# A change to a kernel

A Trainium2 kernel in raw Bass. Each change is traced through the code before it is run; then its result is given, and at the end why.

## The inputs

From the reference program:

~~~python
kernel_name = 'mk_hybrid_d1_jaxref_r8_9f4598'
~~~

The reference program's inputs, by name, type and shape:

~~~text
L0_attn_a_x: float32 [8, 512, 128]
L0_attn_a_W_attn: float32 [128, 384]
L0_attn_a_b_attn: float32 [384]
L0_attn_a_W_proj: float32 [128, 128]
L0_attn_a_b_proj: float32 [128]
L0_attn_b_WQ: float32 [128, 128]
L0_attn_b_WK: float32 [128, 128]
L0_attn_b_WV: float32 [128, 128]
L0_ffn_expert_sel: float32 [64, 128]
L0_ffn_keys: float32 [64, 128, 128]
L0_ffn_values: float32 [64, 128, 128]
~~~

## The kernel

This version passes the check below. Parts that the changes do not touch are left out, as marked.

~~~python
from contextlib import ExitStack
from collections import deque
from itertools import count, zip_longest
import concourse.bass as bass
from concourse import mybir
F32 = mybir.dt.float32
BF16 = mybir.dt.bfloat16
I32 = mybir.dt.int32
U32 = mybir.dt.uint32
ALU = mybir.AluOpType
ACT = mybir.ActivationFunctionType
AX = mybir.AxisListType
ENG = mybir.EngineType
P = 128
B, T, C = 8, 512, 128
TT = T // P
NT = B * TT
NH, HD = 16, 8
NP = NH // 2
NE, TOPK = 64, 4
ROWS = B * T * TOPK
HALF = B // 2
PAGES = 128
assert PAGES * P >= ROWS // 2 + NE * (P - 1)
G = 4
U = 6
GROUPS = PAGES // G
STEPS = GROUPS + 2
AHEAD = 5
FILLS = 16
COMBINE_AT = (12, 19, 26, 33)
MAGIC = 12582912.0
ROOT_BITS = float(0x5F3759DF)
ROOT_STEPS = 3
EPS = 1e-5
SCALE_A = float(HD) ** -0.5
SCALE_B = float(C) ** -0.5
NEG = -1e30
JOBS = [
    (0, 1, "XT", 2), (0, 4, "Q", 2),
    (1, 0, "MROW1", 0), (1, 2, "K", 2), (1, 4, "RK", -2),
    (2, 1, "Y0", -1), (2, 3, "Y1", -1),
    (3, 0, "Y2", -1), (3, 2, "Y3", -1), (3, 4, "YT", -1),
    (4, 1, "PJ", -1), (4, 4, "TB", -2), (5, 0, "MROW0", 1),
    (5, 1, "V", 1),
    (6, 4, "NT", -1), (7, 1, "LG", -1),
]
SLOT_US = 0.8
FIRST_IT, LAST_IT = -3, B + 2
def there_is(name, b):
    return 0 <= b < B and (name != "TB" or b % HALF == HALF - 1)
def job_numbers():
    n, out = 0, {}
    for it in range(FIRST_IT, LAST_IT + 1):
        for _, _, name, off in JOBS:
            if there_is(name, it + off):
                out[name, it + off] = n
                n += 1
    return out
BJOBS = [(1, "S01", 0), (3, "S23", 0), (5, "NT", -1), (6, "LG", -1), (7, "P01", 0), (1, "P23", 0), (3, "XT", 1), (5, "O", 0),
         (6, "Q", 1), (7, "K", 1), (1, "RK", -1), (3, "V", 1), (5, "VO", 1), (6, "TB", -1)]
LAST_IT_B = B + 1
WIN = 192
OUTSIDE = T - WIN
PLACES = 14
BESIDE = {(0, 1): {-1: (10,) + 8 * (1,) + 5 * (0,), 0: PLACES * (1,), 1: 2 * (1,) + 12 * (0,)},
          (1, 0): {6: (0, 0, 0, 0, 0, 0, 1, 1, 1, 1, 1, 1, 1, 0), 7: (1, 0, 1, 1, 0, 1, 1, 1, 1, 0, 1, 0, 1, 0),
                   8: (1, 1, 1, 1, 1, 1, 0, 1, 0, 1, 1, 1, 0, 1)}}
def steps_beside(it, place):
    out = []
    for part, table in BESIDE.items():
        before = sum(n for i in table for p, n in enumerate(table[i]) if (i, p) < (it, place))
        if it in table:
            out += [part + (s,) for s in range(before, min(STEPS, before + table[it][place]))]
    return out
def e_depth(layer, half):
    return 1 if (layer, half) in BESIDE else 2
def bank_numbers():
    n, out = [0] * 8, {}
    for it in range(-1, LAST_IT_B + 1):
        for bank, name, off in BJOBS:
            if there_is(name, it + off):
                out[name, it + off] = bank, n[bank]
                n[bank] += 1
    return out
QK_UNITS = [(1, ((3, 0),)), (0, ((3, 0),)), (1, ((2, 0), (0, 384))), (0, ((2, 0), (0, 384)))]
MASKED = [(384, 512), (384, 512), (256, 512), (256, 512)]
KQ_UNITS = [(0, ((0, 0),)), (1, ((0, 0),)), (0, ((1, 0), (3, 384))), (1, ((1, 0), (3, 384)))]
PROB_AT = (0, 1024, 512, 1536, 2048)
def group_number(layer, half, s):
    return GROUPS * (2 * layer + half) + s
def uses(n, u):
    return (n - u + U - 1) // U
def sent_count(layer, b):
    return 256 * (HALF // 2 * layer + b % HALF // 2 + 1)
def early_steps(it, k):
    j = 8 * (it - B) + k - 3
    return [s for s in (2 * j, 2 * j + 1) if 0 <= s < STEPS]
def e_bank(first, layer, half, n):
    return first + (n % 2 if e_depth(layer, half) == 2 else 0)
def slots():
    for it in range(FIRST_IT, LAST_IT + 1):
        for k in range(8):
            yield it, k
def build(nc, x_d, w_d, bcol_d, wproj_d, bproj_d, trig_row_d, trig_col_d, wqkv_b_d, esel_d, keys_d, values_d, out_d):
    job = job_numbers()
    bjob = bank_numbers()
    with ExitStack() as ctx:
        def sb(name, shape, dt=F32):
            return ctx.enter_context(nc.sbuf_tensor(name, shape, dt))
        def sem(name):
            return ctx.enter_context(nc.semaphore(name))
        qd = nc.dram_tensor("q_parts", [2, NH, 64, T], BF16).ap()
        kd = nc.dram_tensor("k_parts", [2, NH, 64, T], BF16).ap()
        md = nc.dram_tensor("max_rows", [4, 32, T], BF16).ap()
        sorted_d = [nc.dram_tensor(f"sorted_rows{h}", [PAGES * P, C], F32).ap() for h in range(2)]
        result_d = [[nc.dram_tensor(f"result_rows{l}_{h}", [PAGES * P, C], F32).ap() for h in range(2)] for l in range(2)]
# ... lines 118 to 153 left out
        xn0 = sb("xn0", [P, TT, C])
        xn1 = sb("xn1", [P, 2, TT, C])
        st0 = sb("st0", [P, TT, 6])
        mv0 = sb("mv0", [P, TT, 2])
# ... lines 158 to 205 left out
        owner4 = sb("owner_parts", [P, HALF])
        owner4b = sb("owner_wrap", [P, HALF])
        owner = sb("page_owner", [P, 1])
        page_no = sb("page_no", [P, 1])
        ones_f = sb("ones_f", [P, NE])
        rpos = sb("rank_pos", [P, TT, NE])
        prods = [v.rearrange("p (t s e) -> p t s e", t=TT, s=TOPK)
                 for v in (ropea[:, :, :].rearrange("p a n -> p (a n)"), ytwo[:, :, :].rearrange("p a n -> p (a n)"))]
        destf = sb("dest_f", [P, TT * TOPK])
        dest = sb("dest", [P, NT * TOPK], I32)
        tile_e = sb("tile_experts", [1, 2 * PAGES], I32)
        ytf = yts[:, :, :, :].rearrange("p b g n -> p (b g) n")
        yg_far = sb("y_gathered_far", [P, TT, TOPK * C])
        yg_near = vaug[:, :, :, :, :].rearrange("p b t h d -> p b t (h d)")
        yg = (yg_near[:, 0], yg_near[:, 1], yg_far[:, :, :])
# ... lines 221 to 233 left out
        ps = ctx.enter_context(nc.psum_tensor("ps", [P, 8, 512], F32))
# ... lines 235 to 262 left out
        s1_free = sem("s1_free")
        mrow_seq = sem("mrow_seq")
        mrow_out = [sem(f"mrow_out{i}") for i in range(2)]
        mrow_landed = [sem(f"mrow_landed{i}") for i in range(4)]
        s2_ready = sem("s2_ready")
        exp_done = sem("exp_done")
        sel_done = sem("sel_done")
        pv_done = sem("pv_done")
        pv_evac = sem("pv_evac")
        yrc_done = sem("yrc_done")
        top_seq = sem("top_seq")
        oh_done = sem("oh_done")
        pos_seq = sem("pos_seq")
        prod_done = sem("prod_done")
        dest_seq = sem("dest_seq")
        sent = [[sem(f"sent{h}_{i}") for i in range(2)] for h in range(2)]
        zeros_made = sem("zeros_made")
        filled = [sem(f"rows_filled{h}") for h in range(2)]
        done_out = sem("done_out")
        bank_ready = [sem(f"bank_ready{i}") for i in range(8)]
        bank_free = [sem(f"bank_free{i}") for i in range(8)]
        own_seq = sem("own_seq")
        band_made = sem("band_made")
        rested = sem("rested")
        ew_in = sem("expert_weights_in")
        x_in = [sem(f"x_in{i}") for i in range(U)]
        t1_ready, t1_done = sem("t1_ready"), sem("t1_done")
        h_ready, h_done = sem("h_ready"), sem("h_done")
        ktile_done = sem("ktile_done")
        y_ready, y_done = sem("y_ready"), sem("y_done")
        y_sent = [sem(f"y_sent{i}") for i in range(U)]
        yg_in = [sem(f"yg_in{i}") for i in range(3)]
        combined = sem("combined")
        ln2 = sem("ln2")
        ln3 = sem("ln3")
        rstd2 = sem("rstd2")
        rstd3 = sem("rstd3")
        root_seq = sem("root_seq")
        strip_seq = sem("strip_seq")
        sum_seq = sem("sum_seq")
        nrow_done = sem("nrow_done")
        expb_done = sem("expb_done")
        rinv_done = sem("rinv_done")
        NCONST = 10
        NCONSTV = 7
        NPOS = 16
        BANDS = 6
        def scatter_chunk(it, k):
            return (it - 2, k - 5) if k >= 5 else (it - 3, k + 3)
        def evacuated(name, b):
            bank, n = bjob[name, b]
            return bank_free[bank], n + 1
        def apart(layer, expert_step):
            table = BESIDE.get((layer, 1 - layer), {})
            for s in range(sum(sum(places) for places in table.values()), STEPS):
                expert_step(layer, 1 - layer, s)
        def table_made(layer, half):
            b = HALF * half + HALF - 1
            return evacuated("TB", b) if layer else (misc_free, job["TB", b] + 1)
        def column_of(engine, half, page):
            at = PAGES * half + page
            return nc.values_load_multi_w_load_instructions(tile_e[0:1, at:at + G], (engine,), min_val=0, max_val=C * (NE - 1),
                                  skip_runtime_bounds_check_because="the page table holds columns of experts")[1]
        block = ctx.enter_context(nc.Block())
        @block.sync
        def _(sp):
# ... lines 329 to 348 left out
                def write(part, q_rows, k_rows):
                    for d, n, rows in ((qd, 0, q_rows), (kd, 1, k_rows)):
                        for gi in rows:
                            sp.dma_start(d[par, :, 8 * gi:8 * gi + 8, :], part[:, n, :]).then_inc(parts_out, 16)
# ... lines 353 to 358 left out
            def load_parts(g):
                b, hf, s = g // 2, g % 2, g % 4
                sp.wait_ge(parts_out, 192 * (b + 1))
                sp.wait_ge(rows_init, 160)
                if g >= 4:
                    sp.wait_ge(s2_ready, 20 * (g - 3))
                hs = slice(8 * hf, 8 * hf + 8)
                sp.dma_start(qs[:, s, :, :], qd[b % 2, hs].rearrange("(r h) q n -> (h q) r n", h=2)).then_inc(qk_landed[s], 16)
                sp.dma_start(kk[:, s, :, :], kd[b % 2, hs].rearrange("(r h) q n -> (h q) r n", h=2)).then_inc(qk_landed[s], 16)
            def max_rows(g):
                name = ("MROW1" if g % 2 else "MROW0", g // 2)
                s = g % 4
                sp.wait_ge(misc_free, job[name] + 1)
                sp.dma_start(md[s], mt[:, g % 2, :]).then_inc(mrow_out[g % 2], 16)
                sp.wait_ge(mrow_out[g % 2], 16 * (g // 2 + 1))
                for hb in range(2):
                    sp.dma_start(qs[64 * hb + 32:64 * hb + 36, s, :, :],
                                 md[s].rearrange("(r h q) n -> h q r n", h=2, q=4)[hb]).then_inc(mrow_landed[s], 16)
            def expert_weights(dst, src, lo, hi):
                sp.dma_start(dst[:, C * lo:C * hi].rearrange("p (e n) -> p e n", e=hi - lo),
                             src[lo:hi].rearrange("e p n -> p e n")).then_inc(ew_in, 16)
            def freed_weights(s):
                sp.wait_ge(s2_ready, 20 * (4 * B // 2 - 3 + s))
                expert_weights(kw, keys_d, 8 * s, 8 * s + 8)
                expert_weights(vw, values_d, 32 + 8 * s, 40 + 8 * s)
# ... lines 384 to 391 left out
                if k == 4:
                    if 0 <= it + 1 < B:
                        max_rows(2 * it + 2)
                    if 0 <= it + 2 < B:
                        load_parts(2 * it + 4)
                if k == 7 and 0 <= it + 2 < B:
                    load_parts(2 * it + 5)
                if (it, k) == (5, 5):
                    for h in range(2):
                        sp.wait_ge(filled[h], 16 * FILLS // 2)
                    expert_weights(vw, values_d, 0, 32)
                    expert_weights(kw, keys_d, 32, 64)
                if k % 4 == 0 and 0 <= 2 * (it - 7) + k // 4 + 1 < 4:
                    freed_weights(2 * (it - 7) + k // 4 + 1)
            def expert_rows(layer, half):
                for i in range(2):
                    sp.wait_ge(sent[half][i], sent_count(layer, HALF - 2 + i))
                if (layer, half) == (0, 0):
                    sp.wait_ge(pv_done, 4 * B)
                for s in range(GROUPS + AHEAD):
                    if s < GROUPS:
                        n = group_number(layer, half, s)
                        if n >= U:
                            sp.wait_ge(t1_ready, n - U + 1)
                        sp.dma_start(xin[:, G * (n % U):G * (n % U) + G, :],
                                     sorted_d[half].rearrange("(n g p) c -> n p g c", g=G, p=P)[s]).then_inc(x_in[n % U], 16)
                    if s >= AHEAD:
                        n = group_number(layer, half, s - AHEAD)
                        sp.wait_ge(y_done, n + 1)
                        sp.dma_start(result_d[layer][half].rearrange("(n g p) c -> n p g c", g=G, p=P)[s - AHEAD],
                                     yout[:, G * (n % U):G * (n % U) + G, :]).then_inc(y_sent[n % U], 16)
            for layer in range(2):
# ... lines 424 to 431 left out
        def _(pe):
            def begin(name, b):
                n = job[name, b]
                if n:
                    pe.wait_ge(misc_free, n)
            def scores_kq(pr, u):
# ... lines 438 to 444 left out
                def block(hb, pair, j, at):
                    rows, n = slice(64 * hb, 64 * hb + 64), T - P * j
                    return pe.matmul(ps[:, v % 2, at:at + n], kk[rows, s, pair, P * j:P * j + P], qs[rows, s, pair, P * j:T],
                                     start=True, stop=True)
                if u == 4:
                    yield block(p % 2, p - p % 2, 2, 0)
                    yield block(p % 2, p - p % 2 + 1, 2, 256).then_inc(s2_ready, 1)
                else:
                    hb, blocks = KQ_UNITS[u]
                    for n, (j, at) in enumerate(blocks):
                        mm = block(hb, p, j, at)
                        if n == len(blocks) - 1:
                            mm.then_inc(s2_ready, 1)
                        yield mm
            def scores_qk(pr, u):
# ... lines 460 to 466 left out
                bank = ps[:, 2 + n % 4, :]
                def block(hb, pair, i, lo, hi, at, first):
                    rows = slice(64 * hb, 64 * hb + 64)
                    return pe.matmul(bank[:, at:at + hi - lo], qs[rows, s, pair, P * i:P * i + P], kk[rows, s, pair, lo:hi],
                                     start=first, stop=False)
                if u == 4:
                    hb, pair = 1 - p % 2, p - p % 2
                    yield block(hb, pair, 1, 0, 2 * P, 0, True)
                    yield block(hb, pair + 1, 1, P, 2 * P, 2 * P, False)
                    yield block(hb, pair + 1, 1, 0, P, 3 * P, False)
                    lo, hi = P, 3 * P
                else:
                    hb, blocks = QK_UNITS[u]
# ... lines 480 to 488 left out
                yield pe.matmul(masked[:, :, 64:P], high[0][rows, :], high[1][rows, 0:a, 64:P],
                                start=False, stop=True).then_inc(s1_ready, 1)
            def scores(kq, qk):
                for _ in zip_longest(qk, kq):
                    pass
# ... lines 494 to 510 left out
            def logits(bank):
                for t in range(TT):
                    mm = pe.matmul(bank[:, NE * t:NE * t + NE], ntt[:, P * t:P * t + P], esel[:, :], start=True, stop=True)
                return mm
            def ranks(bank, layer, b):
                pe.wait_ge(oh_done, B * layer + b + 1)
                for t in range(TT):
                    for e in (t, *range(t)):
                        for c in range(TOPK):
                            pe.matmul(bank[:, NE * t:NE * t + NE], tri[:, :] if e == t else onesb[:, :], oh[:, e, c, :],
                                      start=(e == t and c == 0), stop=(e == max(t - 1, 0) and c == TOPK - 1))
                for t in range(TT):
                    for c in range(TOPK):
                        mm = pe.matmul(bank[:, NE * TT:NE * TT + NE], onesb[:, :], oh[:, t, c, :],
                                       start=(t == 0 and c == 0), stop=(t == TT - 1 and c == TOPK - 1))
                return mm
            def page_table(bank, layer, half):
                pe.wait_ge(own_seq, 5 * (2 * layer + half) + 5)
                return pe.matmul(bank[0:1, 0:PAGES], owner[:, :], ident[:, :], start=True, stop=True)
# ... lines 530 to 574 left out
                def bank_wait(done, n):
                    emptied = n if e_depth(layer, half) == 1 or n % GROUPS < 2 else n - 1
                    if emptied > 0 and n >= 2:
                        pe.wait_ge(done, emptied)
# ... lines 579 to 608 left out
            for it, k in slots():
                pr = 8 * it + k
                for u in range(5):
# ... lines 612 to 615 left out
                    for slot, unit, name, off in JOBS:
                        if (slot, unit) == (k, u) and there_is(name, it + off):
# ... lines 618 to 620 left out
                            if (name, it + off) == ("XT", 0):
                                pe.wait_ge(in_w_later, 16 * 3)
                                pe.wait_ge(rotated, 13)
                                pe.matmul(pv[:, 0:C], bvrep, wproj[:, :], start=True, stop=True).then_inc(bias_ready, 1)
                for s in early_steps(it, k):
                    expert_step(0, 0, s)
            def attention_b(name, b):
# ... lines 628 to 635 left out
                else:
                    pe.wait_ge(misc_free, len(job))
                if name == "XT":
                    pe.wait_ge(ln2, 13 * b + 13)
# ... lines 640 to 692 left out
            def beside(it, place):
                for step in steps_beside(it, place):
                    expert_step(*step)
            def attend(it, *names):
                for name in names:
                    b = it + {name: off for _, name, off in BJOBS}[name]
                    if there_is(name, b):
                        attention_b(name, b)
# ... lines 701 to 732 left out
            def take(name, b):
                act.wait_ge(misc_ready, job[name, b] + 1)
            def fill(i):
                if i == 0:
                    act.wait_ge(zeros_made, 1)
                half, j = 2 * i // FILLS, i % (FILLS // 2)
                n = 2 * PAGES * P // FILLS
                act.dma_start(sorted_d[half][n * j:n * j + n, :].rearrange("(a p r) c -> p a (r c)", p=P, r=8),
                              zeros.unsqueeze(1).broadcast_to([P, n // (8 * P), 8 * C])).then_inc(filled[half], 16)
# ... lines 742 to 840 left out
            def bank_take(name, b):
                bank, n = bjob[name, b]
                act.wait_ge(bank_ready[bank], n + 1)
                return ps[:, bank, :], bank_free[bank]
# ... lines 845 to 878 left out
            def beside(it, place):
                for step in steps_beside(it, place):
                    expert_step(*step)
            def attend(it, *names):
                offs = {name: off for _, name, off in BJOBS}
                for name in names:
                    b = it + offs.get(name, 0)
                    if 0 <= b < B:
                        attention_b(name, b)
# ... lines 888 to 914 left out
        def _(dve):
            def take(name, b):
                dve.wait_ge(misc_ready, job[name, b] + 1)
            def ln_stats(src, st, mv, rs, b, seq, each=13, applied=None):
                for t in range(TT):
                    nc.vector.bn_stats(st[:, t, :], src[:, t, :]).then_inc(seq, 1)
# ... lines 921 to 928 left out
                dve.wait_ge(seq, each * b + 8)
                nc.vector.tensor_scalar(rs[:, :], mv[:, :, 1], EPS, None, ALU.add).then_inc(seq, 1)
                yield 0.3
            def ln_apply(src, mv, rs, dst, b, seq, rstd):
                dve.wait_ge(rstd, b + 1)
                for t in range(TT):
                    nc.vector.tensor_scalar(dst[:, t, :], src[:, t, :], mv[:, t, 0:1], rs[:, t:t + 1],
                                            ALU.subtract, ALU.mult).then_inc(seq, 1)
                    if t % 2:
                        yield 0.7
# ... lines 939 to 970 left out
            def max_parts(g):
# ... lines 972 to 975 left out
                if g:
                    dve.wait_ge(misc_ready, job["MROW0" if g % 2 else "MROW1", (g - 1) // 2] + 1)
                nc.vector.tensor_scalar(mcut[:, 0, :, 0], mblock[:, :, 3], -1.0, None, ALU.mult).then_inc(mrow_seq, 1)
                yield 0.6
                dve.wait_ge(mrow_seq, q + 1)
                nc.vector.tensor_scalar(mcut[:, 1:, :, 0], mx[:, 1:, :], -1.0, None, ALU.mult).then_inc(mrow_seq, 1)
                yield 0.4
                for i in range(2):
# ... lines 984 to 1001 left out
            def projected_bias():
                dve.wait_ge(in_w_later, 16 * 3)
                dve.wait_ge(bias_ready, 1)
                nc.vector.tensor_tensor(bproj[:, :], bproj[:, :], pv[:, 0:C], ALU.add).then_inc(rotated, 1)
            def head_outputs(i, b):
                take(f"Y{i}", b)
                m = misc.rearrange("p (h d) -> p h d", h=NH)
                if i or b:
                    dve.wait_ge(misc_free, job[f"Y{i}", b])
                nc.vector.reciprocal(yrc[:, :], m[:, :, HD]).then_inc(yrc_done, 1)
                dve.wait_ge(yrc_done, 4 * b + i + 1)
                nc.vector.tensor_tensor(ytok[:, i, :].rearrange("p (h d) -> p h d", h=NH), m[:, :, 0:HD],
                                        yrc[:, :].unsqueeze(2).broadcast_to([P, NH, HD]), ALU.mult).then_inc(misc_free, 1)
            def choose(b, exp_done_sem, exp_done_n):
# ... lines 1016 to 1031 left out
                dve.wait_ge(top_seq, q + 9)
                nc.vector.tensor_copy(idxf[:, :, :], idx8[:, :, 0:TOPK]).then_inc(top_seq, 1)
                yield 0.7
                nc.vector.reciprocal(best[:, :, :], best[:, :, :]).then_inc(top_seq, 1)
                dve.wait_ge(top_seq, q + 11)
                nc.vector.tensor_scalar(top[:, TT * (b % B):TT * (b % B) + TT, :], best[:, :, :], -1.0, None, ALU.mult).then_inc(top_seq, 1)
                yield 0.8
                if b:
# ... lines 1040 to 1045 left out
            def positions(b, bank, ready, ready_n, free, free_n):
# ... lines 1047 to 1051 left out
                def over_tiles(row):
                    return row.unsqueeze(1).broadcast_to([P, TT, NE])
# ... lines 1054 to 1069 left out
                dve.wait_ge(pos_seq, v + 5)
                nc.vector.tensor_scalar(near_pages[:, :], part_pages[:, :], MAGIC, None, ALU.add).then_inc(pos_seq, 1)
                yield 0.3
                dve.wait_ge(pos_seq, v + 6)
                nc.vector.tensor_scalar(pages[:, q, :], near_pages[:, :], -MAGIC, None, ALU.add).then_inc(pos_seq, 1)
                yield 0.3
                dve.wait_ge(pos_seq, v + 7)
# ... lines 1077 to 1081 left out
                dve.wait_ge(pos_seq, v + 9)
                nc.vector.tensor_scalar(ends[:, h, :], upto[:, :], taken, None, ALU.add).then_inc(pos_seq, 1)
                yield 0.3
                dve.wait_ge(pos_seq, v + 10)
# ... lines 1086 to 1101 left out
            def owners(b):
                layer, half = b // B, b % B // HALF
                q = 5 * (2 * layer + half)
                dve.wait_ge(pos_seq, NPOS * (b + 1))
                nc.vector.tensor_scalar(owned[:, :, :], ends[:, :, :], page_no[:, 0:1], None, ALU.is_le).then_inc(own_seq, 1)
                yield 0.4
                dve.wait_ge(own_seq, q + 1)
# ... lines 1109 to 1119 left out
            def page_columns(b, bank, free):
                at = PAGES * (b % B // HALF)
                nc.vector.tensor_scalar(tile_e[0:1, at:at + PAGES], bank[0:1, 0:PAGES], float(C), None, ALU.mult).then_inc(free, 1)
            def position_products(b):
                dve.wait_ge(pos_seq, NPOS * (b + 1))
                if b:
                    dve.wait_ge(dest_seq, 2 * b)
                nc.vector.tensor_tensor(prods[1], oh[:, :, :, :],
                                        rpos[:, :, :].unsqueeze(2).broadcast_to([P, TT, TOPK, NE]), ALU.mult).then_inc(prod_done, 1)
            def destinations(b):
                dve.wait_ge(prod_done, b + 1)
                if b:
                    dve.wait_ge(dest_seq, 2 * b)
                nc.vector.tensor_reduce(destf[:, :], prods[b // B].rearrange("p t s e -> p (t s) e"), AX.X,
                                        ALU.add).then_inc(dest_seq, 1)
                yield 1.2
                dve.wait_ge(dest_seq, 2 * b + 1)
                nc.vector.tensor_copy(dest[:, 16 * (b % B):16 * (b % B) + 16], destf[:, :]).then_inc(dest_seq, 1)
                yield 0.7
            def expert_step(layer, half, s):
                if (layer, half, s) == (0, 0, 0):
                    dve.wait_ge(pv_done, 4 * B)
                if s < GROUPS:
                    n = group_number(layer, half, s)
                    dve.wait_ge(t1_ready, n + 1)
                    if n >= 2:
                        dve.wait_ge(h_ready, n - 1)
                    nc.vector.tensor_copy(xtt[:, n % 2, :], ps[:, e_bank(0, layer, half, n), :]).then_inc(t1_done, 1)
                if 1 <= s <= GROUPS:
                    n = group_number(layer, half, s - 1)
                    dve.wait_ge(h_ready, n + 1)
                    if n >= 2:
                        dve.wait_ge(y_ready, n - 1)
                    nc.vector.tensor_scalar(hidt[:, n % 2, :], ps[:, e_bank(2, layer, half, n), :], 0.0, None, ALU.max).then_inc(h_done, 1)
            def combine(layer, b, some=range(TOPK)):
                n = B * layer + b
                dve.wait_ge(yg_in[n % 3], 256 * (n // 3 + 1))
                for c in some:
                    dve.wait_ge(combined, 16 * n + TT * c)
                    for t in range(TT):
                        xt = x[:, TT * b + t, :]
                        nc.vector.scalar_tensor_tensor(out=xt, in0=yg[n % 3][:, t, C * c:C * c + C],
                                                       scalar=top[:, TT * b + t, c:c + 1], in1=xt,
                                                       op0=ALU.mult, op1=ALU.add).then_inc(combined, 1)
            nc.vector.memset(czero, 0.0).then_inc(consts_v, 1)
            nc.vector.memset(cone, 1.0).then_inc(consts_v, 1)
            nc.vector.memset(mhalf[:, :], -0.5).then_inc(consts_v, 1)
            nc.vector.memset(none_yet[:, :], 0.0).then_inc(consts_v, 1)
            nc.vector.memset(mcut[:, :, :, 3], 0.0).then_inc(consts_v, 1)
            nc.vector.memset(vaug[:, :, :, :, HD + 1:32], 0.0).then_inc(consts_v, 1)
            nc.vector.memset(vaug[:, :, :, :, HD:HD + 1], 1.0).then_inc(consts_v, 1)
            dve.wait_ge(consts, NCONST)
            dve.wait_ge(in_x, 16)
            waiting = deque()
            def finish(*works):
                for work in works:
                    for _ in work:
                        pass
            def advance(work, n):
                for _ in range(n):
                    next(work)
            def between_maxima(us):
                while waiting and us > 0:
                    took = next(waiting[0], None)
                    if took is None:
                        waiting.popleft()
                    else:
                        us -= took
            def route(b):
                yield from choose(b, misc_free, job["LG", b] + 1)
            parts_work = route_work = place_work = owner_work = stats1_work = stats0_work = send_work = ()
            for it, k in slots():
                pr = 8 * it + k + NP
                post, last, nxt = it - 1, it - 2, it + 3
                for u in range(5):
                    at = (k, u)
                    if 0 <= pr < B * NP:
                        maxima(pr, u)
                        if pr % 4 == 3 and u == 4:
                            parts_work = max_parts(pr // 4)
                            waiting.appendleft(parts_work)
                    if at == (0, 2) or at == (4, 2):
                        finish(parts_work)
                    if at == (1, 3):
                        finish(route_work)
                    if at == (1, 4) and 0 <= last < B:
                        place_work = positions(last, misc, misc_ready, job["RK", last] + 1, misc_free, job["RK", last] + 1)
                        next(place_work)
                        waiting.append(place_work)
                        if there_is("TB", last):
                            owner_work = owners(last)
                            waiting.append(owner_work)
                    if at in ((2, 1), (2, 3), (3, 0), (3, 2)) and 0 <= post < B:
                        head_outputs({(2, 1): 0, (2, 3): 1, (3, 0): 2, (3, 2): 3}[at], post)
                    if at == (2, 4):
                        finish(place_work)
                    if at == (4, 1) and 0 <= post < B:
# ... lines 1217 to 1222 left out
                        stats1_work = ln_stats(x[:, TT * b:TT * b + TT, :], st1, mv1, rs1, b, ln1, 9, xn1_done)
                        waiting.append(stats1_work)
                    if at == (4, 0) and 0 <= last < B:
                        send_work = destinations(last)
                        waiting.append(send_work)
                    if at == (4, 3):
                        finish(owner_work)
                    if at == (4, 4):
# ... lines 1231 to 1234 left out
                        if 0 <= nxt < B:
                            if nxt:
                                dve.wait_ge(in_x_rest, 16)
                            stats0_work = ln_stats(x[:, TT * nxt:TT * nxt + TT, :], st0, mv0, rs0, nxt, ln0, 9, xn0_done)
                            waiting.append(stats0_work)
                    if at == (5, 4):
                        finish(stats0_work)
# ... lines 1242 to 1246 left out
                    if at == (7, 2) and 0 <= post < B:
                        route_work = route(post)
                        waiting.append(route_work)
                    between_maxima(SLOT_US if 0 <= pr < B * NP else 99.0)
                for s in early_steps(it, k):
                    expert_step(0, 0, s)
            def bank_take(name, b):
                bank, n = bjob[name, b]
                dve.wait_ge(bank_ready[bank], n + 1)
                return ps[:, bank, :], bank_free[bank]
            def score_rows(b):
                for pair in ("S01", "S23"):
                    o, free = bank_take(pair, b)
                    for t in (int(pair[1]), int(pair[2])):
                        mask = nc.vector.tensor_tensor_reduce(
                            out=probw[:, b % 2, t, 0:WIN], in0=o[:, WIN * (t % 2):WIN * (t % 2) + WIN],
                            in1=band[:, (t > 0) + (t == TT - 1), :], scale=1.0, scalar=-3.0e38, op0=ALU.mult, op1=ALU.max,
                            accum_out=rowmax[:, b % 2, t:t + 1])
                    mask.then_inc(free, 1)
                dve.wait_ge(*evacuated("S01", b))
                dve.wait_ge(*evacuated("S23", b))
                nc.vector.tensor_scalar(nrow[:, b % 2, :], rowmax[:, b % 2, :], -SCALE_B, None, ALU.mult).then_inc(nrow_done, 1)
            def score_out(b):
                dve.wait_ge(expb_done, 2 * b + 2)
# ... lines 1271 to 1304 left out
            def combined_stats(b):
                dve.wait_ge(combined, 16 * b + 16)
                finish(ln_stats(x[:, TT * b:TT * b + TT, :], st0, mv0, rs0, b, ln2))
                inverse_root(rs0, b, ln2, rstd2)
            def beside(it, place):
                for step in steps_beside(it, place):
                    expert_step(*step)
            apart(0, expert_step)
            dve.wait_ge(band_made, BANDS)
            for b in range(-1, LAST_IT_B + 1):
                r, nxt = b - 1, b + 1
                attend, route, prepare = 0 <= b < B, 0 <= r < B, nxt < B
                if attend:
                    score_rows(b)
                beside(b, 0)
                if route:
                    before = (1, r - 2) if r >= 2 else (0, B - 2 + r)
                    dve.wait_ge(sent[before[1] // HALF][r % 2], sent_count(*before))
                    finish(ln_apply(x[:, TT * r:TT * r + TT, :], mv1, rs1, xn1[:, r % 2], r, ln3, rstd3))
                beside(b, 1)
                if prepare:
                    combine(0, nxt, range(0, 2))
                beside(b, 2)
                if prepare:
                    combine(0, nxt, range(2, TOPK))
                beside(b, 3)
                if prepare:
                    combined_stats(nxt)
                beside(b, 4)
                if prepare:
                    if nxt:
                        bank, n = bjob["XT", b]
                        dve.wait_ge(bank_ready[bank], n + 1)
# ... lines 1338 to 1376 left out
            for s in range(STEPS):
                expert_step(1, 1, s)
                if s in COMBINE_AT:
                    combine(1, COMBINE_AT.index(s))
            for b in range(HALF, B):
                combine(1, b)
        @block.gpsimd
        def _(pool):
# ... lines 1385 to 1390 left out
            g.iota(iota_e[:, :], pattern=[[1, NE]], base=0, channel_multiplier=0,
                   allow_small_or_imprecise_dtypes=True).then_inc(consts, 1)
            g.iota(page_no[:, :], pattern=[[1, 1]], base=0, channel_multiplier=1,
                   allow_small_or_imprecise_dtypes=True).then_inc(consts, 1)
            pool.wait_ge(consts, 6)
            g.affine_select(out=ident[:, :], in_=ident[:, :], compare_op=ALU.not_equal, fill=1.0, base=0,
# ... lines 1397 to 1403 left out
            g.memset(wbb[:, 0:5 * P], 0.0).then_inc(swapped, 1)
            pool.wait_ge(swapped, 1)
            g.affine_select(out=swapb, in_=swapb, compare_op=ALU.not_equal, fill=1.0, base=64,
                            pattern=[[-1, P]], channel_multiplier=1).then_inc(swapped, 1)
            g.affine_select(out=maskswap, in_=maskswap, compare_op=ALU.is_ge, fill=NEG, base=64,
                            pattern=[[0, 2], [-1, P]], channel_multiplier=1).then_inc(swapped, 1)
            g.affine_select(out=upper, in_=upper, compare_op=ALU.is_ge, fill=NEG, base=-64,
                            pattern=[[0, 2], [-1, P]], channel_multiplier=1).then_inc(swapped, 1)
            pool.wait_ge(swapped, 4)
            g.affine_select(out=swapb, in_=swapb, compare_op=ALU.not_equal, fill=1.0, base=-64,
                            pattern=[[-1, P]], channel_multiplier=1).then_inc(swapped, 1)
            g.affine_select(out=upper, in_=upper, compare_op=ALU.is_ge, fill=0.0, base=-64,
                            pattern=[[0, 2], [0, P]], channel_multiplier=1).then_inc(swapped, 1)
            pool.wait_ge(swapped, 6)
            g.tensor_tensor(maskswap, maskswap, upper, ALU.add).then_inc(swapped, 1)
            rests = count(1)
            def rest():
                n = next(rests)
                if n > 1:
                    pool.wait_ge(rested, n - 1)
                g.memset(w[:, :], 0.0).then_inc(rested, 1)
            def scatter(b, n):
                g.indirect_dma_start(sorted_d[b // HALF][:, :], bass.IndirectOffsetOnAxis(dest[:, 16 * b + n:16 * b + n + 1], 0),
                                     xn1[:, b % 2, n // TOPK, :], None).then_inc(sent[b // HALF][b % 2], 16)
            def gather(layer, b, lo=0, hi=TT * TOPK, paced=True):
                n = B * layer + b
                if b % HALF == 0 and lo == 0:
                    for u in range(U):
                        pool.wait_ge(y_sent[u], 16 * uses(group_number(layer, b // HALF, GROUPS), u))
                if n >= 3:
                    pool.wait_ge(combined, 16 * (n - 2))
                for i in range(lo, hi):
                    c = i % TOPK
                    g.indirect_dma_start(yg[n % 3][:, i // TOPK, C * c:C * c + C], None, result_d[layer][b // HALF][:, :],
                                         bass.IndirectOffsetOnAxis(dest[:, 16 * b + i:16 * b + i + 1], 0)).then_inc(yg_in[n % 3], 16)
                    if paced:
                        rest()
            def norm(b, mv, rs, rstd, dst, done):
                pool.wait_ge(rstd, b + 1)
                for t in range(TT):
                    g.tensor_scalar(dst[:, t, :], x[:, TT * b + t, :], mv[:, t, 0:1], rs[:, t:t + 1],
                                    ALU.subtract, ALU.mult).then_inc(done, 1)
            pool.wait_ge(consts_v, NCONSTV)
            for it, k in slots():
                if k == 5 and 0 <= it - 1 < B:
                    b = it - 1
                    pool.wait_ge(ln1, 9 * b + 9)
                    g.tensor_tensor(rs1[:, :], rs1[:, :], mhalf[:, :], ALU.pow).then_inc(rstd1, 1)
                    if b >= 2:
                        pool.wait_ge(sent[(b - 2) // HALF][b % 2], sent_count(0, b - 2))
                    norm(b, mv1, rs1, rstd1, xn1[:, b % 2], xn1_done)
                if k == 6 and 0 <= it + 3 < B:
                    b = it + 3
                    pool.wait_ge(ln0, 9 * b + 9)
                    g.tensor_tensor(rs0[:, :], rs0[:, :], mhalf[:, :], ALU.pow).then_inc(rstd0, 1)
                    if b:
                        pool.wait_ge(misc_ready, job["XT", b - 1] + 1)
                    norm(b, mv0, rs0, rstd0, xn0, xn0_done)
                pr = 8 * it + k
                if 0 <= pr < B * NP:
                    pool.wait_ge(exp_done, 5 * pr + 5)
                    pb = prob[:, (pr // 2) % 2, pr % 2, :]
                    for lo, hi, n in ((0, 2048, 4), (2048, 2560, 2)):
                        v = pb[:, lo:hi].rearrange("p (a n) -> p a n", a=n)[:, :, 0:P]
                        g.affine_select(out=v, in_=v, compare_op=ALU.is_ge, fill=0.0, base=0,
                                        pattern=[[0, n], [1, P]], channel_multiplier=-1)
# ... lines 1470 to 1489 left out
                if 0 <= b < B:
                    if k == 3:
                        pool.wait_ge(pos_seq, NPOS * (b + 1))
                        if b:
                            pool.wait_ge(dest_seq, 2 * b)
                        g.tensor_tensor(prods[0], oh[:, :, :, :],
                                        rpos[:, :, :].unsqueeze(2).broadcast_to([P, TT, TOPK, NE]), ALU.mult).then_inc(prod_done, 1)
                b, c = scatter_chunk(it, k)
                if 0 <= b < B:
                    if c == 0:
                        if b % HALF == 0:
                            pool.wait_ge(filled[b // HALF], 16 * FILLS // 2)
                        pool.wait_ge(dest_seq, 2 * b + 2)
                        pool.wait_ge(xn1_done, TT * b + TT)
                    for n in (2 * c, 2 * c + 1):
                        scatter(b, n)
                        if it >= B + 1:
                            rest()
            pool.wait_ge(pv_done, 4 * B)
            g.memset(band, 1.0).then_inc(band_made, 1)
            pool.wait_ge(misc_ready, job["Y3", B - 1] + 1)
            g.memset(probw[:, :, :, WIN + 1:], 0.0).then_inc(band_made, 1)
            pool.wait_ge(band_made, 1)
            g.affine_select(out=band, in_=band, compare_op=ALU.is_ge, fill=0.0, base=0,
                            pattern=[[0, 3], [1, WIN]], channel_multiplier=-1).then_inc(band_made, 1)
            pool.wait_ge(band_made, 3)
            g.affine_select(out=band, in_=band, compare_op=ALU.is_ge, fill=0.0, base=63,
                            pattern=[[0, 3], [-1, WIN]], channel_multiplier=1).then_inc(band_made, 1)
            pool.wait_ge(band_made, 4)
            g.memset(band[:, 0, 0:32], 0.0).then_inc(band_made, 1)
            g.memset(band[:, 2, 160:WIN], 0.0).then_inc(band_made, 1)
            gather(0, 0)
            gather(0, 1)
            for b in range(-1, LAST_IT_B + 1):
                far, late = b + 3, b - 2
                paced = b < 2 or 5 < b <= B
                if b <= 1:
                    gather(0, far, paced=b < 1)
                if 0 <= late < B:
                    pool.wait_ge(dest_seq, 2 * (B + late) + 2)
                    pool.wait_ge(ln3, 13 * late + 13)
                    pool.wait_ge(t1_ready, GROUPS * (late // HALF + 1))
                    for n in range(TT * TOPK):
                        scatter(late, n)
                        if paced:
                            rest()
                if 1 < b < B - 3:
                    gather(0, far, paced=False)
            for b in range(B):
                gather(1, b, paced=b < HALF - 1)
def kernel(**inputs):
    import numpy as np
    import concourse.bacc as bacc
    from concourse.bass_utils import run_bass_kernel_spmd
    a = {k: np.ascontiguousarray(v) for k, v in inputs.items()}
    swap = np.arange(C) ^ 1
    wa, ba = a["L0_attn_a_W_attn"], a["L0_attn_a_b_attn"]
    theta = (1.0 / np.float32(10000.0) ** (np.arange(0, HD, 2, dtype=np.float32) / np.float32(HD))).astype(np.float32)
    angle = (np.arange(C) // HD).astype(np.float32) * theta[(np.arange(C) % HD) // 2]
    sign = np.where(np.arange(C) % 2 == 0, -1.0, 1.0).astype(np.float32)
    trig = np.stack([np.cos(angle), np.sin(angle) * sign]).astype(np.float32)
    arrays = {
        "x": a["L0_attn_a_x"].reshape(B * T, C),
        "w": np.concatenate([wa[:, 0:C], wa[:, 0:C][:, swap], wa[:, C:2 * C], wa[:, C:2 * C][:, swap], wa[:, 2 * C:]], axis=1),
        "bcol": np.stack([ba[0:C], ba[0:C][swap], ba[C:2 * C], ba[C:2 * C][swap], ba[2 * C:]], axis=1),
        "wproj": a["L0_attn_a_W_proj"],
        "bproj": a["L0_attn_a_b_proj"],
        "trig_row": trig.reshape(2 * C),
        "trig_col": trig.T,
        "wb": np.concatenate([a["L0_attn_b_WQ"], a["L0_attn_b_WK"], a["L0_attn_b_WV"]], axis=1),
        "esel": a["L0_ffn_expert_sel"].T,
        "keys": a["L0_ffn_keys"],
        "values": a["L0_ffn_values"],
    }
    arrays = {f"in_{k}": np.ascontiguousarray(v) for k, v in arrays.items()}
    nc = bacc.Bacc("TRN2", target_bir_lowering=False, num_devices=1, dynamic_dma_scratch_size=8192)
    args = [nc.dram_tensor(k, v.shape, F32, kind="ExternalInput").ap() for k, v in arrays.items()]
    out = nc.dram_tensor("out", (B * T, C), F32, kind="ExternalOutput").ap()
    build(nc, *args, out)
    r = run_bass_kernel_spmd(nc, [arrays], core_ids=[0])
    return r.results[0]["out"].reshape(B, T, C)
~~~

## The check

Each version is built for the chip and then run in the instruction-level simulator with its race detector on. The run must end, and the outputs must be finite and agree with the reference within bounds. A version can fail by a data race, a semaphore race, a deadlock, NaN or inf, wrong values, a read of memory that it has not written, or a refusal by the build. The simulator fills memory that was never written with NaN and refuses most reads of bytes that still belong to an earlier tile.

## Change 1, to the kernel above

~~~diff
--- before.py
+++ after.py
@@ -28,6 +28,8 @@
 STEPS = GROUPS + 2
 AHEAD = 5
 FILLS = 16
+LANES = 4
+FLIGHT = 3
 COMBINE_AT = (12, 19, 26, 33)
 MAGIC = 12582912.0
 ROOT_BITS = float(0x5F3759DF)
@@ -91,8 +93,19 @@
     return GROUPS * (2 * layer + half) + s
 def uses(n, u):
     return (n - u + U - 1) // U
-def sent_count(layer, b):
-    return 256 * (HALF // 2 * layer + b % HALF // 2 + 1)
+def transfer_order():
+    out = [("scatter", 0, b) for b in range(B)] + [("gather", 0, 0), ("gather", 0, 1)]
+    for b in range(-1, LAST_IT_B + 1):
+        far, late = b + 3, b - 2
+        if b <= 1:
+            out.append(("gather", 0, far))
+        if 0 <= late < B:
+            out.append(("scatter", 1, late))
+        if 1 < b < B - 3:
+            out.append(("gather", 0, far))
+    return out + [("gather", 1, b) for b in range(B)]
+def landed_count(kind, layer, b):
+    return 16 * TT * TOPK // LANES * (transfer_order().index((kind, layer, b)) + 1)
 def early_steps(it, k):
     j = 8 * (it - B) + k - 3
     return [s for s in (2 * j, 2 * j + 1) if 0 <= s < STEPS]
@@ -275,7 +288,7 @@
         pos_seq = sem("pos_seq")
         prod_done = sem("prod_done")
         dest_seq = sem("dest_seq")
-        sent = [[sem(f"sent{h}_{i}") for i in range(2)] for h in range(2)]
+        landed = [sem(f"landed{i}") for i in range(LANES)]
         zeros_made = sem("zeros_made")
         filled = [sem(f"rows_filled{h}") for h in range(2)]
         done_out = sem("done_out")
@@ -283,7 +296,6 @@
         bank_free = [sem(f"bank_free{i}") for i in range(8)]
         own_seq = sem("own_seq")
         band_made = sem("band_made")
-        rested = sem("rested")
         ew_in = sem("expert_weights_in")
         x_in = [sem(f"x_in{i}") for i in range(U)]
         t1_ready, t1_done = sem("t1_ready"), sem("t1_done")
@@ -291,7 +303,6 @@
         ktile_done = sem("ktile_done")
         y_ready, y_done = sem("y_ready"), sem("y_done")
         y_sent = [sem(f"y_sent{i}") for i in range(U)]
-        yg_in = [sem(f"yg_in{i}") for i in range(3)]
         combined = sem("combined")
         ln2 = sem("ln2")
         ln3 = sem("ln3")
@@ -404,8 +415,8 @@
                 if k % 4 == 0 and 0 <= 2 * (it - 7) + k // 4 + 1 < 4:
                     freed_weights(2 * (it - 7) + k // 4 + 1)
             def expert_rows(layer, half):
-                for i in range(2):
-                    sp.wait_ge(sent[half][i], sent_count(layer, HALF - 2 + i))
+                for lane in landed:
+                    sp.wait_ge(lane, landed_count("scatter", layer, HALF * half + HALF - 1))
                 if (layer, half) == (0, 0):
                     sp.wait_ge(pv_done, 4 * B)
                 for s in range(GROUPS + AHEAD):
@@ -1153,7 +1164,8 @@
                     nc.vector.tensor_scalar(hidt[:, n % 2, :], ps[:, e_bank(2, layer, half, n), :], 0.0, None, ALU.max).then_inc(h_done, 1)
             def combine(layer, b, some=range(TOPK)):
                 n = B * layer + b
-                dve.wait_ge(yg_in[n % 3], 256 * (n // 3 + 1))
+                for lane in landed:
+                    dve.wait_ge(lane, landed_count("gather", layer, b))
                 for c in some:
                     dve.wait_ge(combined, 16 * n + TT * c)
                     for t in range(TT):
@@ -1319,7 +1331,8 @@
                 beside(b, 0)
                 if route:
                     before = (1, r - 2) if r >= 2 else (0, B - 2 + r)
-                    dve.wait_ge(sent[before[1] // HALF][r % 2], sent_count(*before))
+                    for lane in landed:
+                        dve.wait_ge(lane, landed_count("scatter", *before))
                     finish(ln_apply(x[:, TT * r:TT * r + TT, :], mv1, rs1, xn1[:, r % 2], r, ln3, rstd3))
                 beside(b, 1)
                 if prepare:
@@ -1416,16 +1429,17 @@
                             pattern=[[0, 2], [0, P]], channel_multiplier=1).then_inc(swapped, 1)
             pool.wait_ge(swapped, 6)
             g.tensor_tensor(maskswap, maskswap, upper, ALU.add).then_inc(swapped, 1)
-            rests = count(1)
-            def rest():
-                n = next(rests)
-                if n > 1:
-                    pool.wait_ge(rested, n - 1)
-                g.memset(w[:, :], 0.0).then_inc(rested, 1)
+            transfers = count()
+            def next_lane():
+                n = next(transfers)
+                if n >= FLIGHT:
+                    pool.wait_ge(landed[(n - FLIGHT) % LANES], 16 * ((n - FLIGHT) // LANES + 1))
+                return landed[n % LANES]
             def scatter(b, n):
+                lane = next_lane()
                 g.indirect_dma_start(sorted_d[b // HALF][:, :], bass.IndirectOffsetOnAxis(dest[:, 16 * b + n:16 * b + n + 1], 0),
-                                     xn1[:, b % 2, n // TOPK, :], None).then_inc(sent[b // HALF][b % 2], 16)
-            def gather(layer, b, lo=0, hi=TT * TOPK, paced=True):
+                                     xn1[:, b % 2, n // TOPK, :], None).then_inc(lane, 16)
+            def gather(layer, b, lo=0, hi=TT * TOPK):
                 n = B * layer + b
                 if b % HALF == 0 and lo == 0:
                     for u in range(U):
@@ -1434,10 +1448,9 @@
                     pool.wait_ge(combined, 16 * (n - 2))
                 for i in range(lo, hi):
                     c = i % TOPK
+                    lane = next_lane()
                     g.indirect_dma_start(yg[n % 3][:, i // TOPK, C * c:C * c + C], None, result_d[layer][b // HALF][:, :],
-                                         bass.IndirectOffsetOnAxis(dest[:, 16 * b + i:16 * b + i + 1], 0)).then_inc(yg_in[n % 3], 16)
-                    if paced:
-                        rest()
+                                         bass.IndirectOffsetOnAxis(dest[:, 16 * b + i:16 * b + i + 1], 0)).then_inc(lane, 16)
             def norm(b, mv, rs, rstd, dst, done):
                 pool.wait_ge(rstd, b + 1)
                 for t in range(TT):
@@ -1450,7 +1463,8 @@
                     pool.wait_ge(ln1, 9 * b + 9)
                     g.tensor_tensor(rs1[:, :], rs1[:, :], mhalf[:, :], ALU.pow).then_inc(rstd1, 1)
                     if b >= 2:
-                        pool.wait_ge(sent[(b - 2) // HALF][b % 2], sent_count(0, b - 2))
+                        for lane in landed:
+                            pool.wait_ge(lane, landed_count("scatter", 0, b - 2))
                     norm(b, mv1, rs1, rstd1, xn1[:, b % 2], xn1_done)
                 if k == 6 and 0 <= it + 3 < B:
                     b = it + 3
@@ -1503,8 +1517,6 @@
                         pool.wait_ge(xn1_done, TT * b + TT)
                     for n in (2 * c, 2 * c + 1):
                         scatter(b, n)
-                        if it >= B + 1:
-                            rest()
             pool.wait_ge(pv_done, 4 * B)
             g.memset(band, 1.0).then_inc(band_made, 1)
             pool.wait_ge(misc_ready, job["Y3", B - 1] + 1)
@@ -1522,21 +1534,18 @@
             gather(0, 1)
             for b in range(-1, LAST_IT_B + 1):
                 far, late = b + 3, b - 2
-                paced = b < 2 or 5 < b <= B
                 if b <= 1:
-                    gather(0, far, paced=b < 1)
+                    gather(0, far)
                 if 0 <= late < B:
                     pool.wait_ge(dest_seq, 2 * (B + late) + 2)
                     pool.wait_ge(ln3, 13 * late + 13)
                     pool.wait_ge(t1_ready, GROUPS * (late // HALF + 1))
                     for n in range(TT * TOPK):
                         scatter(late, n)
-                        if paced:
-                            rest()
                 if 1 < b < B - 3:
-                    gather(0, far, paced=False)
+                    gather(0, far)
             for b in range(B):
-                gather(1, b, paced=b < HALF - 1)
+                gather(1, b)
 def kernel(**inputs):
     import numpy as np
     import concourse.bacc as bacc
~~~

### Trace

1. Hunks in the diff's order.
- Constants `LANES = 4`, `FLIGHT = 3`.
- `sent_count` goes; `transfer_order()` and `landed_count(kind, layer, b)` arrive.
- The four `sent` semaphores become four `landed` lanes.
- `rested` goes.
- Three `yg_in` semaphores go.
- `expert_rows` (SP) waits on every lane before loading `sorted_d`.
- `combine` (DVE) waits on every lane before reading `yg[n % 3]`.
- The DVE route branch waits on every lane before `ln_apply` writes `xn1[:, r % 2]`.
- Pool: `rest()` (a memset of `w`) goes, `next_lane()` arrives; `scatter` and `gather` increment a rotating lane.
- Pool `norm` into `xn1[:, b % 2]` waits on the lanes.
- The `paced` arguments and the `rest()` calls in the slot loop and the tail go.

2. Does one lane ever carry two transfers in flight? `if n >= FLIGHT: pool.wait_ge(landed[(n - FLIGHT) % LANES], 16 * ((n - FLIGHT) // LANES + 1))`. By hand:
- n=0, 1, 2: no wait, lanes 0, 1, 2.
- n=3: waits lane 0 >= 16 (transfer 0), increments lane 3.
- n=4: waits lane 1 >= 16 (transfer 1), increments lane 0. Transfer 0 had landed before n=3 was issued.
- n=5: waits lane 2 >= 16, increments lane 1, whose transfer 1 landed at n=4.
- n=100: waits transfer 97, lane 1, 16*(24+1)=400; increments lane 0, last used by transfer 96, which was waited for before n=99.
- n=511: waits transfer 508, lane 0, 16*128=2048; increments lane 3, last used by 507, waited for before n=510.
Each lane has at most one outstanding DMA. The Trainium skill, DMA page, says two DMAs in flight on one semaphore can fill each other's count, and that only the full 16 means landed. Here every threshold is a multiple of 16 and the previous user of the lane is complete, so only the intended increments can meet it.

3. Does `landed_count` agree with the lane totals? `16 * TT * TOPK // LANES` = 16*4*4//4 = 64. A batch is 16 transfers, which is 4 per lane and 64 per lane. Every batch begins at a multiple of 16, so at lane 0, provided each batch issues exactly 16. `gather` always runs with the defaults lo=0, hi=16 at the printed calls; the tail scatter runs `range(TT * TOPK)` = 16. The slot scatter remains to be checked.

4. Slot loop: `scatter_chunk` gives (it-2, k-5) for k>=5, otherwise (it-3, k+3). For b=0: it=2, k=5, 6, 7 gives c=0, 1, 2; it=3, k=0..4 gives c=3..7. Each c issues n=2c and 2c+1, so 16 in total. b=1 starts at it=3, k=5, after b=0 has ended. b=7: it=9, k=5..7 and it=10, k=0..4; LAST_IT = B+2 = 10, so it is complete. The order is eight scatters, batch indices 0..7, matching the list's first comprehension.

5. The tail order against `transfer_order`. Pool issues gather(0,0) and gather(0,1): indices 8, 9. Then:
- b=-1: gather far=2, index 10. b=0: gather 3, index 11. b=1: gather 4, index 12.
- b=2: scatter late=0, index 13; gather 5, index 14.
- b=3: scatter 1, index 15; gather 6, index 16.
- b=4: scatter 2, index 17; gather 7, index 18.
- b=5..9: scatters 3..7, indices 19..23.
- gather(1, 0..7): indices 24..31.
The list function uses the same conditions (`b <= 1`, `0 <= late < B`, `1 < b < B - 3`) in the same order. Total 32*16 = 512 transfers, each lane ending at 2048, equal to `landed_count("gather", 1, 7)` = 64*32. The wait is attainable. Old counts reached 256*6 = 1536 on `yg_in[0]` and `yg_in[1]`. For a ceiling on a semaphore's value the Trainium skill does not say.

6. Pool `norm`: could it wait for a transfer it has not issued? At it=b+1, k=5 it waits for `landed_count("scatter", 0, b - 2)` = 64*(b-1). Scatter b-2 finished its last chunk at it=b+1, k=4, one slot earlier. For b=2: it=3, k=5, needs 64 on each lane; transfers 0..15 were issued by it=3, k=4. For b=7: it=8, needs 384, with 96 transfers issued. Nothing of batch b-1 is issued before this point, since `norm` precedes the scatter in the slot. Attainable, and all four lanes together cover all 16 reads of `xn1[:, b % 2]`.

7. DVE `ln_apply` overwriting `xn1`: r=0 uses (0, 6), value 64*7=448, parity 0; r=1 uses (0, 7), 512, parity 1; r=2 uses (1, 0), index 13, 896; r=7 uses (1, 5), index 21, 1408. The previous reader of `xn1[:, r % 2]` is in each case exactly that batch. Covered.

8. Can an accumulated lane count create a cycle, now that DVE waits through gathers as well as scatters? r=3 at DVE b=4 waits for scatter(1, 1), index 15, so gather(0, 5), index 14, must land. That gather waits `combined` >= 48, which is combine(0, 2), done by DVE at b=1. gather(0, 6) needs combine(0, 3), DVE b=2; gather(0, 7) needs combine(0, 4), DVE b=3. Scatter(1, 1) needs ln3 for r=1, DVE b=2. All lie earlier in DVE order. The gathers already preceded these scatters in Pool's queue, so the added condition is only that they land, and an issued DMA does not wait on a semaphore (Trainium skill, DMA page). No cycle.

9. SP `expert_rows`: (0,0) waits index 3, 256; (0,1) index 7, 512; (1,0) index 19, 1280; (1,1) index 23, 1536. Does (1,0) stall against its consumers? Scatter(1, 3) is issued at Pool b=5 after ln3 for r=3, DVE b=4, and gather(0, 7). `BESIDE[(1,0)]` starts its steps at iteration 6, place 6. DVE's ln_apply for r=5 precedes it and needs the same scatter(1, 3). `y_sent` for layer 0 half 1, needed by gather(0, 4), comes from steps in iterations -1..1 and `result_d` stores, which depend on scatter (0, 7) only. Progress holds. The lane values also imply every scatter of that half has landed, so the `sorted_d` reads are ordered.

10. `combine` reads `yg[n % 3]`: first combine(0, 0), index 8, 576 per lane; the middle one (0, 7), index 18, 1216; the last 2048. Each means all 16 column blocks of that buffer landed. The reverse hazard keeps its line: `pool.wait_ge(combined, 16 * (n - 2))` precedes any gather for n>=3. In the last phase combine(1, 3) at s=33 needs gather(1, 3), which needs `combined` >= 144, combine(1, 0) at s=12; gather(1, 4), which waits for `y_sent` of (1,1), comes after it. No circular wait.

11. What went with `rest()`? It waited only on `rested` and wrote zeros to `w`. Scatter still waits `dest_seq`, `xn1_done`, `filled`, `ln3`, `t1_ready`; gather still waits `y_sent` and `combined`. Could a reader have needed the zeros in `w`? No printed line reads them, and the first `rest()` occurred after the projections had consumed the weights; the fills use `zeros` under `zeros_made`. Pending Pool descriptors are now bounded to three indirect DMAs of 128 rows, which tightens the formerly unpaced stretches.

12. Build points: `count` was already imported and used at this same place; the `landed` list is created before the block functions; semaphores drop from eight to four; SBUF and PSUM are untouched. The DMA operands are unchanged. Parts of `expert_step`, `positions` and others are left out; the diff alters only the shown lines of them.

13. Weighing: no fault is found. The riskiest new access is the DVE read of `yg` under rotating counts, which depends on exact batch alignment; it is closed by `transfer_order` matching Pool's issue order and by `if n >= FLIGHT: pool.wait_ge(...)` keeping one DMA per lane. The remaining doubt is the unstated ceiling on semaphore values at 2048. The forecast is a pass.

Verdict before the run: it passes the check (chance of passing: 90 in 100).

### Result

The version passed the check. It also gave the right result on a Trainium2 chip.

## Why change 1 passed

A near version failed with a semaphore race:

~~~text
SemaphoreRace: Pool (I-23655) waits for semaphore $147 sent0_0 >= 16, which can be met by Pool (I-23634) (incremented it to 16) and also by Pool (I-23652) (incremented it to 48): on hardware the wait may pass after either.
~~~

From that version to this one (the hunks that bear on the fault; 6 others are left out):

~~~diff
--- before.py
+++ after.py
@@ -29,4 +29,5 @@
 AHEAD = 5
 FILLS = 16
+LANES = 4
 FLIGHT = 3
 COMBINE_AT = (12, 19, 26, 33)
@@ -93,6 +94,17 @@
 def uses(n, u):
     return (n - u + U - 1) // U
-def sent_count(layer, b):
-    return 256 * (HALF // 2 * layer + b % HALF // 2 + 1)
+def transfer_order():
+    out = [("scatter", 0, b) for b in range(B)] + [("gather", 0, 0), ("gather", 0, 1)]
+    for b in range(-1, LAST_IT_B + 1):
+        far, late = b + 3, b - 2
+        if b <= 1:
+            out.append(("gather", 0, far))
+        if 0 <= late < B:
+            out.append(("scatter", 1, late))
+        if 1 < b < B - 3:
+            out.append(("gather", 0, far))
+    return out + [("gather", 1, b) for b in range(B)]
+def landed_count(kind, layer, b):
+    return 16 * TT * TOPK // LANES * (transfer_order().index((kind, layer, b)) + 1)
 def early_steps(it, k):
     j = 8 * (it - B) + k - 3
@@ -277,5 +289,5 @@
         prod_done = sem("prod_done")
         dest_seq = sem("dest_seq")
-        sent = [[sem(f"sent{h}_{i}") for i in range(2)] for h in range(2)]
+        landed = [sem(f"landed{i}") for i in range(LANES)]
         zeros_made = sem("zeros_made")
         filled = [sem(f"rows_filled{h}") for h in range(2)]
@@ -1417,17 +1430,14 @@
             pool.wait_ge(swapped, 6)
             g.tensor_tensor(maskswap, maskswap, upper, ALU.add).then_inc(swapped, 1)
-            in_flight, pieces = deque(), Counter()
-            def wait_for_room():
-                if len(in_flight) == FLIGHT:
-                    landed, n = in_flight.popleft()
-                    pool.wait_ge(landed, n)
-            def issued(landed):
-                pieces[landed] += 16
-                in_flight.append((landed, pieces[landed]))
-                return landed
+            transfers = count()
+            def next_lane():
+                n = next(transfers)
+                if n >= FLIGHT:
+                    pool.wait_ge(landed[(n - FLIGHT) % LANES], 16 * ((n - FLIGHT) // LANES + 1))
+                return landed[n % LANES]
             def scatter(b, n):
-                wait_for_room()
+                lane = next_lane()
                 g.indirect_dma_start(sorted_d[b // HALF][:, :], bass.IndirectOffsetOnAxis(dest[:, 16 * b + n:16 * b + n + 1], 0),
-                                     xn1[:, b % 2, n // TOPK, :], None).then_inc(issued(sent[b // HALF][b % 2]), 16)
+                                     xn1[:, b % 2, n // TOPK, :], None).then_inc(lane, 16)
             def gather(layer, b, lo=0, hi=TT * TOPK):
                 n = B * layer + b
@@ -1439,7 +1449,7 @@
                 for i in range(lo, hi):
                     c = i % TOPK
-                    wait_for_room()
+                    lane = next_lane()
                     g.indirect_dma_start(yg[n % 3][:, i // TOPK, C * c:C * c + C], None, result_d[layer][b // HALF][:, :],
-                                         bass.IndirectOffsetOnAxis(dest[:, 16 * b + i:16 * b + i + 1], 0)).then_inc(issued(yg_in[n % 3]), 16)
+                                         bass.IndirectOffsetOnAxis(dest[:, 16 * b + i:16 * b + i + 1], 0)).then_inc(lane, 16)
             def norm(b, mv, rs, rstd, dst, done):
                 pool.wait_ge(rstd, b + 1)
~~~

The easiest place to break is the Pool throttle, which waits for one transfer while two later ones are still flying. `return landed[n % LANES]` spreads four consecutive transfers over four semaphores, and the wait before transfer n is for transfer n-3. Lane n % 4 was last used by n-4, already waited for before n-1 was issued. So at each throttle wait the lane waited on has one possible incrementer: at n=3, lane 0 >= 16 can be met by transfer 0 alone. The deciding rule is in the Trainium skill's DMA page: DMAs in flight together must not share a semaphore whose intermediate count is waited for.

The near version had the same `FLIGHT = 3` but incremented `sent[b // HALF][b % 2]` for a whole batch. Its first three scatters put 16, 32 and 48 on `sent0_0`. The wait before the fourth, `sent0_0 >= 16`, could be met by the first or by a later one; the message names increments to 16 and to 48.

The batch waits hold because `transfer_order()` matches Pool's issue order, 16 transfers per batch, so `landed_count` gives 64 per lane per batch, and consumers wait for all four lanes.

The trace in hindsight. Step 2 decided it, with steps 3 to 5 aligning the counts. False: step 5, "1536 on `yg_in[0]` and `yg_in[1]`": n = 1, 4, 7, 10, 13 gives `yg_in[1]` five batches, 1280; only `yg_in[0]` reached 1536. Step 9, stores "depend on scatter (0, 7) only": they also wait `y_done`, and loads wait `t1_ready`. Neither alters the finding. Step 11 rests on left-out lines for when the projections finished with `w` and whether anything reads its zeros. Steps 8 and 9 leave parts of `expert_step` unseen. The simulator pass settles the doubts about a count of 2048 and about a cycle there; the chip gave the right result too.

To carry over. When a DMA queue is throttled by waiting for its oldest transfer, check that no other transfer in flight increments the same semaphore: at least as many lanes as transfers in flight, with totals counted in issue order.
